# A change to a kernel

A Trainium2 kernel in raw Bass. Each change is traced through the code before it is run; then its result is given, and at the end why.

## The inputs

From the reference program:

~~~python
kernel_name = 'mk_gnn_ffn_d1_gnn_r32_0107b0'
~~~

The reference program's inputs, by name, type and shape:

~~~text
x: float32 [625, 256]
src: int32 [20000]
dst: int32 [20000]
L0_gnn_W0: float32 [512, 256]
L0_gnn_b0: float32 [256]
L0_gnn_W1: float32 [512, 256]
L0_gnn_b1: float32 [256]
L0_gnn_W2: float32 [512, 256]
L0_gnn_b2: float32 [256]
L0_gnn_Wf: float32 [1024, 256]
L0_gnn_bf: float32 [256]
L0_ffn_Wg: float32 [256, 8]
L0_ffn_bg: float32 [8]
L0_ffn_W1: float32 [8, 256, 512]
L0_ffn_b1: float32 [8, 512]
L0_ffn_W2: float32 [8, 512, 256]
L0_ffn_b2: float32 [8, 256]
~~~

## The kernel

This version passes the check below. Parts that the changes do not touch are left out, as marked.

~~~python
import concourse.bass as bass
from concourse import mybir
from contextlib import ExitStack
import numpy as np
NODES = 625
EDGES = 20000
D = 256
LEVELS = 3
EXPERTS = 8
HID = 512
EPS = 1e-5
P = 128
NT = -(-NODES // P)
# ... lines 14 to 19 stand in the diff
ET = EDGES // EP
EH = 2
EQ = ET // EH
assert EP * ET == EDGES and EQ * EH == ET and EQ <= P
CT = 4
UNITS = ET // CT
UNROLL = 8
# ... lines 27 to 30 left out
CHUNKS = UNROLL + 2 * (UNITS - UNROLL)
# ... lines 32 to 45 left out
AW = NPAD + WD
# ... lines 47 to 60 left out
def build(nc, x, src, dst, W, B, Wf, bf, Wg, bg, W1, b1, W2, b2, out):
# ... lines 62 to 65 left out
    AX = mybir.AxisListType
    ds = bass.ds
    ctx = ExitStack()
    with ctx:
        def sb(name, shape, dt, scope=ctx):
            return scope.enter_context(nc.sbuf_tensor(name, shape, dt))
        def sem(name):
            return ctx.enter_context(nc.semaphore(name))
# ... lines 74 to 77 left out
        x_sb = sb("x_sb", [P, NT, D], f32)
        x1_sb = sb("x1_sb", [P, NT, D], f32)
        ident = sb("ident", [P, P], f32)
        ones_sq = sb("ones_sq", [P, P], f32r)
# ... lines 82 to 85 left out
        std = sb("std", [P, NT], f32)
        rstd = sb("rstd", [P, NT], f32)
        var_eps = sb("var_eps", [P, NT], f32)
# ... lines 89 to 96 left out
        z0 = sb("z0", [P, KC, NPAD], f32, gnn)
# ... lines 98 to 103 left out
        w_stage = sb("w_stage", [P, 3, KC, D], f32, gnn)
        w_hi = sb("w_hi", [P, 2, KC, 3 * D], f32r, gnn)
        w_lo = sb("w_lo", [P, 2, KC, 3 * D], f32r, gnn)
        b_level = sb("b_level", [P, LEVELS - 1, D], f32, gnn)
        b0_col = sb("b0_col", [P, KC], f32, gnn)
        a_f = sb("a_f", [P, NT, AW], f32, gnn)
        a_hi = sb("a_hi", [P, NT, AW], f32r, gnn)
        cnt_f = sb("cnt_f", [P, NPAD], f32, gnn)
# ... lines 112 to 116 left out
        ys_hi = sb("ys_hi", [P, NT, D], f32r, gnn)
        ys_lo = sb("ys_lo", [P, NT, D], f32r, gnn)
        xn = x1_sb
        src_nat = sb("src_nat", [EQ, EH, EP], i32, gnn)
        dst_nat = sb("dst_nat", [EQ, EH, EP], i32, gnn)
# ... lines 122 to 124 left out
        edge_key = sb("edge_key", [EP, ET], f32, gnn)
        edge_rel = sb("edge_rel", [EP, 2, ET], i16, gnn)
        span = sb("span", [EQ, 2], f32, gnn)
        span_diag = sb("span_diag", [EQ, 2, EQ], f32, gnn)
# ... lines 129 to 196 left out
        bank = [ctx.enter_context(nc.psum_tensor(f"bank{i}", [P, 512], f32)) for i in range(2)]
        cnt_ps = ctx.enter_context(nc.psum_tensor("cnt_ps", [P, 1024], f32))
        bank += [cnt_ps[:, 0:512], cnt_ps[:, 512:1024]]
        bank += [ctx.enter_context(nc.psum_tensor("bank4", [P, 512], f32))]
        g_ps = [ctx.enter_context(nc.psum_tensor(f"g_ps{i}", [P, 512], f32)) for i in range(3)]
# ... lines 202 to 206 left out
        x_in = sem("x_in")
        small_in = sem("small_in")
        w_in = [sem(f"w_in{l}") for l in range(LEVELS + 1)]
# ... lines 210 to 215 left out
        w_split = sem("w_split")
# ... lines 217 to 224 left out
        span_ready = sem("span_ready")
        span_ps = sem("span_ps")
        span_read = sem("span_read")
        max_read = sem("max_read")
        edge_t_done = sem("edge_t_done")
        edge_col_done = sem("edge_col_done")
        edge_key_done = sem("edge_key_done")
        tables = sem("tables")
        base_ready = sem("base_ready")
# ... lines 234 to 239 stand in the diff
        gen_zeroed = sem("gen_zeroed")
        gen_base = sem("gen_base")
        gen_turn = sem("gen_turn")
# ... lines 243 to 250 left out
        var_ready = sem("var_ready")
        std_ready = sem("std_ready")
        rstd_ready = sem("rstd_ready")
        rstd_rough = sem("rstd_rough")
# ... lines 255 to 259 left out
        own0_ready = sem("own0_ready")
        own0_scaled = sem("own0_scaled")
        z0_ready = sem("z0_ready")
# ... lines 263 to 265 left out
        a_written = sem("a_written")
        meta_ready = sem("meta_ready")
        a_added = sem("a_added")
        cnt_done = sem("cnt_done")
        cnt_read = sem("cnt_read")
        rdeg_ready = sem("rdeg_ready")
        b0_in = sem("b0_in")
# ... lines 273 to 277 left out
        ys_ready = sem("ys_ready")
        z_done = sem("z_done")
# ... lines 280 to 309 left out
        x1_stored = sem("x1_stored")
# ... lines 311 to 313 left out
        HALVES = [(0, 3 * P), (3 * P, NPAD)]
        Z_OUT = [(h, c) for h in range(2) for c in range(KC)]
        def part(i):
            (h, c) = Z_OUT[i]
            return slice(HALVES[h][0], min(HALVES[h][1], USED)), c
        def xn_bank(i):
            (a, b) = HALVES[Z_OUT[i][0]]
            return (bank[2], bank[3], bank[4], g_ps[0])[i][:, 0:b - a]
# ... lines 322 to 327 stand in the diff
        def ys_bank(l, t):
            return bank[(4, 2, 3, 2, 3)[t] if l == 0 else (4, 2, 3)[t % 3]][:, 0:D]
        COLS = [slice(0, SPLIT), slice(SPLIT, NPAD)]
        def gather_ps(h):
            return (bank[0], g_ps[1])[h][:, 0:D].rearrange("p (k s) -> p k s", k=KC)
# ... lines 333 to 336 left out
        def experts_of(kind, a, b):
            _, ids = nc.values_load_multi_w_load_instructions(
# ... lines 339 to 370 left out
        def edge_cols(a):
            return bank[3 + a][0:EP, 0:ET].rearrange("p (j q) -> p q j", j=EH)
# ... lines 373 to 375 left out
        def _(sp):
            def load_weights(l):
                if l < LEVELS:
                    sp.dma_start(w_stage[:, 0:2, :, :],
                                 W[l].rearrange("(h k p) d -> p h k d", h=2, k=KC)).then_inc(w_in[l], 16)
                sp.dma_start(w_stage[:, 2, :, :],
                             Wf[l * D:(l + 1) * D, :].rearrange("(k p) d -> p k d", k=KC)).then_inc(w_in[l], 16)
            sp.dma_start(dst_nat[:], dst.rearrange("(q j e) -> q j e", j=EH, e=EP)).then_inc(dst_in, 16)
# ... lines 384 to 390 stand in the diff
            sp.dma_start(b0_col[:], B[0].rearrange("(k p) -> p k", k=KC), allow_slow_non_contiguous=True)\
                .then_inc(b0_in, 16)
            sp.dma_start(wg_sb[:], Wg.rearrange("(k p) e -> p k e", k=KC)).then_inc(ffn_w_in, 16)
            sp.dma_start(bg_bc[:], bg.partition_broadcast(P)).then_inc(ffn_w_in, 16)
            for e in range(EXPERTS):
# ... lines 396 to 402 stand in the diff
                    sp.wait_ge(ut_ready, 4)
                    sp.wait_ge(consts, 9)
                    for e in range(EXPERTS):
                        sp.dma_start(b1_bc[:, e, :], b1[e].partition_broadcast(P)).then_inc(b1_in, 16)
                    sp.dma_start(b2_bc[:], b2.rearrange("e d -> (e d)").partition_broadcast(P)
                                 .rearrange("p (e d) -> p e d", e=EXPERTS)).then_inc(b2_in, 16)
# ... lines 409 to 415 stand in the diff
            sp.dma_start(x2_rows[NPAD:, :], x2_f[:, 0, :]).then_inc(x2_stored, 16)
            sp.wait_ge(experts_ready, 2)
            more = pairs(sp)
            is_odd = odd_tile(sp)
            for h in range(2):
                sp.wait_ge(x_got[h], more * 16 + 16)
            sp.wait_ge(scattered, more * 32 + is_odd * 16 + FIXED * 16)
            sp.sem_inc(all_scattered, 1)
        @block.gpsimd
        def _(pool):
            n = [0]
            def chain(ins):
                n[0] += 1
                ins.then_inc(pool_chain, 1)
                pool.wait_ge(pool_chain, n[0])
            pool.memset(x_sb[:, NT - 1, :], 0.0).then_inc(x_zeroed, 1)
# ... lines 432 to 462 left out
            def split_weights(l):
                r = l % 2
                pool.wait_ge(w_in[l], 32 if l < LEVELS else 16)
                if l >= 2:
                    pool.wait_ge(z_done, 4 * (l - 1))
                    pool.wait_ge(g_added, l - 1)
                parts = [(2, w_stage[:, 2, :, :])]
                if l < LEVELS:
                    chain(pool.tensor_tensor(w_stage[:, 0, :, :], w_stage[:, 0, :, :], w_stage[:, 1, :, :], ALU.subtract))
                    parts = [(0, w_stage[:, 1, :, :]), (1, w_stage[:, 0, :, :]), (2, w_stage[:, 2, :, :])]
                for i, part in parts:
                    pool.tensor_copy(w_hi[:, r, :, i * D:(i + 1) * D], part).then_inc(pool_chain, 1)
                    n[0] += 1
                pool.wait_ge(pool_chain, n[0])
                for i, part in parts:
                    pool.tensor_tensor(w_lo[:, r, :, i * D:(i + 1) * D], part,
                                       w_hi[:, r, :, i * D:(i + 1) * D].bitcast(f32), ALU.subtract)\
                        .then_inc(pool_chain, 1)
                    n[0] += 1
                pool.wait_ge(pool_chain, n[0])
                pool.sem_inc(w_split, 1)
            pool.wait_ge(span_read, 2)
            pool.wait_ge(max_read, 2)
            pool.wait_ge(consts, 5)
            lo, hi = span_bc[0:1, 0, :], span_bc[0:1, 1, :]
            chain(pool.tensor_tensor(over[:], hi, limit[:], ALU.subtract))
            chain(pool.tensor_tensor(flags[:, 0:CHUNKS], over[:], lo, ALU.subtract))
            chain(pool.tensor_tensor(flags[:, CHUNKS:2 * CHUNKS - 2], hi[:, 0:CHUNKS - 2], lo[:, 2:], ALU.subtract))
            pool.tensor_scalar(flags[:, 2 * CHUNKS - 2:], lo[:, SPLIT_CHUNK:SPLIT_CHUNK + 2], -1.0,
                               float(SPLIT - 1), ALU.mult, ALU.add).then_inc(flagged, 1)
            pool.wait_ge(xn_ready, NT)
# ... lines 494 to 503 stand in the diff
            split_weights(3)
            pool.wait_ge(x1_ready, NT)
            small = dict(allow_small_or_imprecise_dtypes=True)
# ... lines 507 to 511 left out
            pool.affine_select(out=iota_e[:], in_=iota_e[:], compare_op=ALU.is_ge, fill=-1.0, base=NODES - 1,
# ... lines 513 to 526 left out
            def scatter(b, rows):
                pool.indirect_dma_start(
                    out=out, out_offset=bass.IndirectOffsetOnAxis(ap=rows, axis=0),
# ... lines 530 to 536 stand in the diff
                pool.wait_ge(y_ready, s + 1)
                scatter(s % 4, row_of[:, s:s + 1])
                if AHEAD + s < FIXED + 4:
# ... lines 540 to 564 left out
        def _(act):
# ... lines 566 to 569 left out
            def key_table(g):
                w = TURN_W[g]
                act.copy(turn_keys(g), count_key[:, :, 0:w].unsqueeze(3).broadcast_to((P, NT, w, CT)))\
                    .then_inc(tables, 1)
# ... lines 574 to 576 left out
            act.copy(edge_nat[:, 0, :, :], lo_nat[:]).then_inc(edge_nat_done, 1)
# ... lines 578 to 580 left out
            act.copy(edge_rel[:, 0, :].rearrange("p (q j) -> p q j", j=EH), edge_cols(0)).then_inc(edge_col_done, 1)
# ... lines 582 to 584 left out
            def chunk_starts(a):
                _, starts = nc.values_load_multi_w_load_instructions(
                    base_i[0:1, a:a + 8], engines=(mybir.EngineType.Activation,), min_val=0, max_val=NODES - 1,
                    skip_runtime_bounds_check_because="the least of a chunk's node numbers, which are below NODES")
                return starts
            def write_pair(g, a, starts):
                for k in (a, a + 1):
                    act.wait_ge(pane_done, k + 1)
                    if k >= 2:
                        act.wait_ge(a_written, k - 1)
                    act.copy((a_hi, a_f)[k % 2][:, :, ds(starts[k - a], TURN_W[g])],
                             pane(k).rearrange("p (n w) -> p n w", n=NT)).then_inc(a_written, 1)
            def write_chunks(g, a, b):
                for a in range(a, b, 8):
# ... lines 599 to 610 stand in the diff
            def w_upper(i):
                act.copy(w_hi[:, 0, :, i * D:(i + 1) * D], w_stage[:, (1, 0, 2)[i], :, :]).then_inc(w_hi_done, 1)
            def ht_upper(i):
                (h, c) = Z_OUT[i]
                act.wait_ge(xn_t_done, i + 1)
                a, b = HALVES[h]
                act.copy(ht_hi[:, c, a:b], xn_bank(i)).then_inc(ht_hi_done, 1)
            def own0_out(i):
                cols, c = part(i)
                act.wait_ge(own0_ps, i + 1)
                act.activation(z0[:, c, cols], own0_bank(i), ACT.Identity, bias=b0_col[:, c:c + 1])\
                    .then_inc(own0_ready, 1)
            def ys_upper(l, t):
                if l:
                    act.wait_ge(ys_f_ready, (l - 1) * NT + t + 1)
                    act.copy(ys_hi[:, t, :], ys_f[:, t, :]).then_inc(ys_hi_done, 1)
# ... lines 627 to 651 stand in the diff
                    write_pair(g, chunks_before(u) + 2 * j, starts[2 * j:2 * j + 2])
                return starts[4:]
# ... lines 654 to 677 stand in the diff
                    act.wait_ge(gen_written, turn * UNROLL + (c + 2))
                    act.wait_ge(gen_done, turn * UNROLL + (c + 1))
                    act.copy(a_f[:, :, ds(start, WD)], gen_pane(c)).then_inc(gen_written, 1)
            act.wait_ge(meta_ready, 1)
            with act.If(general(act) > 0):
                act.sem_inc(gen_written, 2)
                act.wait_ge(gen_ready, 1)
                with act.Fori(0, pass_count(act)) as v:
                    act.wait_ge(gen_base, v + 1)
                    act.sem_inc(pass_begun, 1)
# ... lines 688 to 693 stand in the diff
                    if l == 0:
                        act.wait_ge(z0_ready, i + 1)
                    else:
                        act.wait_ge(z_done, 4 * l + i + 1)
                    act.activation(ut_hi[:, c, cols], z0[:, c, cols] if l == 0 else z_bank(i), ACT.Relu)\
                        .then_inc(ut_hi_done, 1)
                if l < LEVELS - 1:
# ... lines 701 to 706 left out
            act.wait_ge(var_ready, 2)
            act.activation(std[:], var_eps[:], ACT.Sqrt).then_inc(std_ready, 1)
# ... lines 709 to 747 left out
        def _(dve):
# ... lines 749 to 754 left out
            def chain(ins):
                mark(ins)
                wait_marked()
# ... lines 758 to 769 left out
            def read_span(a, op, done):
                dve.tensor_reduce(span_bc[:, a, 0:UNROLL], span_cols(a)[:, 0:2 * UNROLL].rearrange("p (c h) -> p c h", h=2),
                                  AX.X, op).then_inc(done, 1)
                dve.tensor_copy(span_bc[:, a, UNROLL:], span_cols(a)[:, 2 * UNROLL:]).then_inc(done, 1)
# ... lines 774 to 780 left out
            dve.wait_ge(span_ps, 1)
# ... lines 782 to 788 left out
            def hot_pair(b):
                u, w = 2 * b, TURN_W[2 * b // UNROLL]
                if u >= RING:
                    dve.wait_ge(pane_done, chunks_before(u - RING + 2))
                rel = edge_rel[:, :, u * CT:(u + 2) * CT].rearrange("p a (c i) -> p a c i", i=CT)
                dve.tensor_tensor(hot_lo[:, u % RING:u % RING + 2, :, :],
                                  iota_lo[0:EP].unsqueeze(1).broadcast_to((EP, 2, P, CT)),
                                  rel[:, 0].unsqueeze(2).broadcast_to((EP, 2, P, CT)), ALU.is_equal)
                dve.tensor_tensor(hot_keys(u, 2),
                                  turn_keys(u // UNROLL)[0:EP].rearrange("p n w i -> p (n w) i").unsqueeze(1)
                                  .broadcast_to((EP, 2, NT * w, CT)),
                                  rel[:, 1].unsqueeze(2).broadcast_to((EP, 2, NT * w, CT)), ALU.is_equal)\
                    .then_inc(hot_made, 2)
            dve.wait_ge(tables, 2)
            dve.wait_ge(edge_col_done, 2)
# ... lines 804 to 815 stand in the diff
            for t in range(NT):
# ... lines 817 to 852 stand in the diff
            def ys_lower(l, t):
                dve.wait_ge(ys_hi_done, l * NT + t + 1)
                if l == 0:
                    dve.tensor_tensor(ys_lo[:, t, :], ys_bank(l, t), ys_hi[:, t, :].bitcast(f32),
                                      ALU.subtract).then_inc(ys_ready, 1)
                else:
                    dve.tensor_tensor(ys_lo[:, t, :], ys_f[:, t, :], ys_hi[:, t, :].bitcast(f32), ALU.subtract)\
                        .then_inc(ys_ready, 1)
            def ys_full(l, t):
                dve.wait_ge(ys_done, l * NT + t + 1)
                dve.scalar_tensor_tensor(ys_f[:, t, :], ys_bank(l, t), rdeg_col[:, t:t + 1], b_level[:, l - 1, :],
                                         ALU.mult, ALU.add).then_inc(ys_f_ready, 1)
            def add_halves(h, ready):
                dve.wait_ge(a_written, ready)
# ... lines 867 to 886 stand in the diff
                                  edge_key[:].rearrange("p (c i) -> p c i", i=CT),
                                  gen_span[0:EP, 0, :].unsqueeze(2).broadcast_to((EP, UNITS, CT)), ALU.subtract)
                dve.tensor_copy(gen_base_i, gen_span[0:1, 0, :]).then_inc(gen_base, 1)
# ... lines 890 to 904 left out
            with dve.If(general(dve) > 0):
# ... lines 906 to 911 left out
                dve.tensor_tensor(gen_width, gen_span[0:1, 1, :], gen_span[0:1, 0, :], ALU.subtract).then_inc(gen_step, 1)
                dve.wait_ge(gen_step, 5)
                dve.tensor_reduce(widest, gen_width, AX.X, ALU.max).then_inc(gen_step, 1)
# ... lines 915 to 917 left out
                dve.tensor_reduce(passes, needed, AX.X, ALU.add).then_inc(gen_step, 1)
                dve.wait_ge(gen_step, 8)
                dve.memset(a_f[:], 0.0).then_inc(gen_zeroed, 1)
# ... lines 921 to 923 left out
                dve.wait_ge(edge_key_done, 1)
                with dve.Fori(0, pass_count(dve)) as v:
# ... lines 926 to 931 left out
                        gen_hot_turn(v * TURNS + g, g)
                    dve.tensor_scalar(gen_span[:, 0, :], gen_span[:, 0, :], float(WD), float(NPAD),
# ... lines 934 to 950 stand in the diff
                dve.scalar_tensor_tensor(ut_lo[:, c, cols], z0[:, c, cols] if l == 0 else z_bank(i), 0.0,
# ... lines 952 to 969 stand in the diff
            dve.wait_ge(rdeg_ready, 1)
            dve.wait_ge(bf_added, 16)
            dve.wait_ge(small_in, 16 * (LEVELS - 1))
            dve.wait_ge(g_added, 1)
            for t in range(NT):
                dve.tensor_tensor(x1_sb[:, t, :], g_tile(t), x_sb[:, t, :], ALU.add).then_inc(x_added, 1)
            for l in range(1, LEVELS):
# ... lines 977 to 986 left out
            for t in range(NT):
                same_bank = [u for u in range(NT) if u // 2 == t // 2]
                dve.wait_ge(g_done, same_bank[-1] + 1)
                dve.scalar_tensor_tensor(x1_sb[:, t, :], g_tile(t), rdeg_col[:, t:t + 1], x1_sb[:, t, :],
                                         ALU.mult, ALU.add).then_inc(x1_ready, 1)
# ... lines 992 to 1133 left out
        def _(pe):
# ... lines 1135 to 1151 left out
            def ys_product(l, t):
                r, cols, o = l % 2, slice(t * P, (t + 1) * P), ys_bank(l, t)
                (hi, lo) = (ht_hi, ht_lo) if l == 0 else (ut_hi, ut_lo)
                for k in range(KC):
                    last = exact3(o, (hi[:, k, cols], lo[:, k, cols]),
                                  (w_hi[:, r, k, 0:D], w_lo[:, r, k, 0:D]), k == 0, k == KC - 1)
                last.then_inc(ys_done, 1)
            def own0_product(i):
                cols, c = part(i)
                m = slice(D + c * P, D + (c + 1) * P)
                for k in range(KC):
                    last = exact3(own0_bank(i), (w_hi[:, 0, k, m], w_lo[:, 0, k, m]),
                                  (ht_hi[:, k, cols], ht_lo[:, k, cols]), k == 0, k == KC - 1)
                last.then_inc(own0_ps, 1)
            def g_product(l, t, hi, lo, first=False):
                r, cols = l % 2, slice(t * P, (t + 1) * P)
# ... lines 1168 to 1172 left out
            def sum_unit(u):
                if u % 2 == 0:
                    pe.wait_ge(hot_made, u + 2)
                for k, i0, n_i in chunks_of(u):
                    if k >= PANES:
                        pe.wait_ge(a_written, k - PANES + 1)
                    for i in range(i0, i0 + n_i):
                        last = pe.matmul(pane(k), hot_lo[:, u % RING, :, i], hot_keys(u)[:, 0, :, i],
                                         start=i == i0, stop=i == i0 + n_i - 1, skip_group_check=True)
                    last.then_inc(pane_done, 1)
            def sum_turn(g):
                for u in range(g * UNROLL, (g + 1) * UNROLL):
                    sum_unit(u)
            for u in range(UNROLL // 2):
                sum_unit(u)
            pe.wait_ge(span_ready, 2)
            pe.matmul(span_cols(1), ones_sq[0:EQ, :].bitcast(f32), span_diag[:, 1, :], start=True, stop=True)\
                .then_inc(span_ps, 1)
# ... lines 1191 to 1203 stand in the diff
                    last = pe.transpose(xn_bank(i)[:, t * P - a:(t + 1) * P - a], xn[:, t, c * P:(c + 1) * P], ident[:])
                last.then_inc(xn_t_done, 1)
# ... lines 1206 to 1235 stand in the diff
                    pe.wait_ge(gen_written, turn * UNROLL + (c + 1))
                    if c % GRING == 0:
                        pe.wait_ge(gen_hot, turn * UNROLL + (c + GRING))
                    for i in range(CT):
                        last = pe.matmul(bank[c % 2][:, 0:NT * WD], hot_lo[:, c % GRING, :, i],
                                         gen_keys()[:, c % GRING, :, i], start=i == 0, stop=False, skip_group_check=True)
                    last.then_inc(gen_free, 1)
                    pe.wait_ge(gen_written, turn * UNROLL + (c + 2))
                    pe.matmul(gen_pane(c), ident[:], a_f[:, :, ds(start, WD)], start=False, stop=True,
                              skip_group_check=True).then_inc(gen_done, 1)
            pe.wait_ge(meta_ready, 1)
            is_general = general(pe)
            with pe.If(is_general > 0):
                pe.sem_inc(gen_free, GRING)
                pe.wait_ge(gen_ready, 1)
                with pe.Fori(0, pass_count(pe)) as v:
                    pe.wait_ge(gen_base, v + 1)
                    pe.sem_inc(pass_begun, 1)
# ... lines 1254 to 1282 stand in the diff
                    exact3(z_bank(i), (w_hi[:, l % 2, k, D + c * P:D + (c + 1) * P],
                                       w_lo[:, l % 2, k, D + c * P:D + (c + 1) * P]),
                           (ut_hi[:, k, cols], ut_lo[:, k, cols]), k == 0, False)
            def add_h(l):
                for t in range(NT):
                    step = g_product(l, t, ut_hi, ut_lo, l == 1)
# ... lines 1289 to 1298 stand in the diff
                    own_part(l, 1)
                    for t in range(NT):
                        if t == 1:
# ... lines 1302 to 1304 left out
                        ys_product(l, t)
                    pe.wait_ge(ys_f_ready, (l - 1) * NT + 3)
                    own_part(l, 3)
                    pe.wait_ge(x_added, NT)
                    add_h(l)
                    pe.wait_ge(ys_f_ready, l * NT)
# ... lines 1311 to 1331 stand in the diff
                g_product(LEVELS, t, ut_hi, ut_lo).then_inc(g_done, 1)
            pe.wait_ge(ffn_w_in, 16 * (2 + 2 * EXPERTS))
            for k in range(KC):
                last = pe.matmul(bank[2][:, 0:EXPERTS], ones_sq[:].bitcast(f32), wg_sb[:, k, :], start=k == 0,
                                 stop=k == KC - 1, skip_group_check=True)
# ... lines 1337 to 1342 left out
            def gate(t):
                pe.wait_ge(xc_t_ready, t + 1)
                o = bank[4][:, t * EXPERTS:(t + 1) * EXPERTS]
                for k in range(KC):
                    last = pe.matmul(o, xc_t[:, k, t * P:(t + 1) * P], wg_sb[:, k, :], start=k == 0, stop=k == KC - 1,
                                     skip_group_check=True)
# ... lines 1349 to 1363 left out
            pe.matmul(before, tri_bf[:], both_bf[:].rearrange("p t e -> p (t e)"), start=True, stop=False,
                      skip_group_check=True)
# ... lines 1366 to 1368 left out
            for t in range(NT):
                last = pe.matmul(total, ones_bf[:], both_bf[:, t, :], start=False, stop=t == NT - 1,
                                 skip_group_check=True)
# ... lines 1372 to 1461 left out
~~~

## The check

Each version is built for the chip and then run in the instruction-level simulator with its race detector on. The run must end, and the outputs must be finite and agree with the reference within bounds. A version can fail by a data race, a semaphore race, a deadlock, NaN or inf, wrong values, a read of memory that it has not written, or a refusal by the build. The simulator fills memory that was never written with NaN and refuses most reads of bytes that still belong to an earlier tile. The race detector takes semaphore waits and drains, with what follows from them, as order. Queue order serves between TensorE's matmuls and transposes, except in the row-tile case below; on another engine it does not order a compute instruction's write after an earlier compute instruction's read, whatever the distance. It also counts as data races, when nothing orders them, two engines on one PSUM bank and 32-partition quadrant, reads included; two matmuls from different row tiles of one tiling mode into one bank and quadrant; and two Pool instructions in which different Q7 cores both read or both write the same 16 partitions, the cores being counted from each operand's start partition. A wait on an engine's compute instruction covers its earlier compute instructions. Most reads of SBUF or PSUM bytes last written under another tensor's name are refused, padding included.

## Change 1, to the kernel above

~~~diff
--- before.py
+++ after.py
@@ -14,6 +14,7 @@
 NPAD = NT * P
 USED = NODES + NODES % 2
 LAST = NODES - (NT - 1) * P
+EVEN = LAST // 16 * 16
 KC = D // P
 HC = HID // P
 EP = 125
@@ -234,6 +235,8 @@
         a_zeroed = sem("a_zeroed")
         w_diffed = sem("w_diffed")
         w_hi_done = sem("w_hi_done")
+        w1_diffed = sem("w1_diffed")
+        w1_hi_done = sem("w1_hi_done")
         hot_made = sem("hot_made")
         pane_done = sem("pane_done")
         gen_ready = sem("gen_ready")
@@ -322,6 +325,12 @@
         def z_bank(i):
             cols, _ = part(i)
             return bank[i][:, 0:cols.stop - cols.start]
+        def z0_bank(i):
+            cols, _ = part(i)
+            return (bank[2], bank[3], bank[0], bank[1])[i][:, 0:cols.stop - cols.start]
+        def cnt_bank(h):
+            (a, b) = HALVES[h]
+            return g_ps[h][:, 0:b - a]
         def own0_bank(i):
             cols, _ = part(i)
             return (g_ps[0], bank[4])[i % 2][:, 0:cols.stop - cols.start]
@@ -384,7 +393,8 @@
             sp.dma_start(src_nat[:], src.rearrange("(q j e) -> q j e", j=EH, e=EP)).then_inc(src_in, 16)
             sp.wait_ge(x_zeroed, 1)
             sp.dma_start(x_sb[:, 0:NT - 1, :], x_rows).then_inc(x_in, 16)
-            sp.dma_start(x_sb[0:LAST, NT - 1, :], x[(NT - 1) * P:NODES, :]).then_inc(x_in, 16)
+            sp.dma_start(x_sb[0:EVEN, NT - 1, :], x[(NT - 1) * P:(NT - 1) * P + EVEN, :]).then_inc(x_in, 16)
+            sp.dma_start(x_sb[EVEN:LAST, NT - 1, :], x[(NT - 1) * P + EVEN:NODES, :]).then_inc(x_in, 16)
             load_weights(0)
             for l in range(1, LEVELS):
                 sp.dma_start(b_level[:, l - 1, :], B[l].partition_broadcast(P)).then_inc(small_in, 16)
@@ -396,7 +406,7 @@
                 sp.dma_start(w1_sb[:, e, :, :], W1[e].rearrange("(k p) h -> p k h", k=KC)).then_inc(ffn_w_in, 16)
                 sp.dma_start(w2_sb[:, e, :, :], W2[e].rearrange("(k p) d -> p k d", k=HC)).then_inc(ffn_w_in, 16)
             for l in range(1, LEVELS + 1):
-                sp.wait_ge(w_split, l)
+                sp.wait_ge(w_split, l + 1)
                 load_weights(l)
                 if l == 2:
                     sp.wait_ge(g_added, 1)
@@ -409,7 +419,8 @@
             sp.wait_ge(x1_ready, NT)
             sp.dma_start(out[0:(NT - 1) * P, :].rearrange("(t p) d -> p t d", p=P), x1_sb[:, 0:NT - 1, :])\
                 .then_inc(x1_stored, 16)
-            sp.dma_start(out[(NT - 1) * P:NODES, :], x1_sb[0:LAST, NT - 1, :]).then_inc(x1_stored, 16)
+            sp.dma_start(out[(NT - 1) * P:(NT - 1) * P + EVEN, :], x1_sb[0:EVEN, NT - 1, :]).then_inc(x1_stored, 16)
+            sp.dma_start(out[(NT - 1) * P + EVEN:NODES, :], x1_sb[EVEN:LAST, NT - 1, :]).then_inc(x1_stored, 16)
             sp.dma_start(out[SPARE:, :], x1_sb[:, 0, :]).then_inc(x1_stored, 16)
             sp.wait_ge(x2_f_done, NT)
             sp.dma_start(x2_rows[0:NPAD, :].rearrange("(t p) d -> p t d", p=P), x2_f[:]).then_inc(x2_stored, 16)
@@ -494,10 +505,19 @@
             pool.dma_start(x_sb[:], bf.unsqueeze(0).unsqueeze(0).broadcast_to((P, NT, D)), accum_op=ALU.add)\
                 .then_inc(bf_added, 16)
             pool.wait_ge(a_added, 2 * NT)
+            pool.wait_ge(w_in[1], 32)
+            pool.tensor_tensor(w_stage[:, 0, :, :], w_stage[:, 0, :, :], w_stage[:, 1, :, :], ALU.subtract)\
+                .then_inc(w1_diffed, 1)
+            for i, n_hi in ((0, 1), (1, 3), (2, 3)):
+                pool.wait_ge(w1_hi_done, n_hi)
+                if i == 1:
+                    pool.wait_ge(w1_diffed, 1)
+                last = pool.tensor_tensor(w_lo[:, 1, :, i * D:(i + 1) * D], w_stage[:, (1, 0, 2)[i], :, :],
+                                          w_hi[:, 1, :, i * D:(i + 1) * D].bitcast(f32), ALU.subtract)
+            last.then_inc(w_split, 1)
             pool.iota(iota_key.rearrange("p (n w) i -> p n w i", n=NT),
                       pattern=[[KEY, NT], [1, WD], [0, CT]], base=0, channel_multiplier=0,
                       allow_small_or_imprecise_dtypes=True).then_inc(consts, 1)
-            split_weights(1)
             split_weights(2)
             pool.iota(iota_pos[:], pattern=[[1, P], [0, 2 * NT]], base=0, channel_multiplier=0,
                       allow_small_or_imprecise_dtypes=True).then_inc(pos_ready, 1)
@@ -530,7 +550,7 @@
                     in_=y_sb[:, b, :], in_offset=None, compute_op=ALU.add).then_inc(scattered, 16)
             for s in range(2, AHEAD):
                 gather(s, row_of[:, s:s + 1])
-            pool.wait_ge(x1_stored, 48)
+            pool.wait_ge(x1_stored, 64)
             for s in range(FIXED):
                 if s:
                     pool.wait_ge(scattered, s * 16)
@@ -599,12 +619,6 @@
                     starts = chunk_starts(a)
                     for k in range(a, a + 8, 2):
                         write_pair(g, k, starts[k - a:k - a + 2])
-            write_chunks(0, 0, 8)
-            key_table(2)
-            act.wait_ge(edge_col_done, 3)
-            act.copy(edge_key[:].rearrange("p (q j) -> p q j", j=EH), edge_cols(1)).then_inc(edge_key_done, 1)
-            act.wait_ge(var_ready, 1)
-            act.activation(std[:], var_eps[:], ACT.Sqrt).then_inc(std_ready, 1)
             def xn_row(t):
                 act.activation(xn[:, t, :], x_sb[:, t, :], ACT.Identity, bias=shift[:, t:t + 1], scale=rstd[:, t:t + 1])\
                     .then_inc(xn_ready, 1)
@@ -627,25 +641,45 @@
                     return
                 act.wait_ge(ys_done, t + 1)
                 act.copy(ys_hi[:, t, :], ys_bank(l, t)).then_inc(ys_hi_done, 1)
-            write_chunks(1, 8, 16)
+            starts = chunk_starts(0)
+            write_pair(0, 0, starts[0:2])
+            write_pair(0, 2, starts[2:4])
+            act.wait_ge(var_ready, 1)
+            act.activation(std[:], var_eps[:], ACT.Sqrt).then_inc(std_ready, 1)
+            write_pair(0, 4, starts[4:6])
+            key_table(2)
+            write_pair(0, 6, starts[6:8])
+            act.wait_ge(edge_col_done, 3)
+            act.copy(edge_key[:].rearrange("p (q j) -> p q j", j=EH), edge_cols(1)).then_inc(edge_key_done, 1)
+            act.wait_ge(w_in[0], 32)
+            w_upper(0)
+            starts = chunk_starts(8)
+            for j in range(4):
+                write_pair(1, 8 + 2 * j, starts[2 * j:2 * j + 2])
+            starts = chunk_starts(16)
+            write_pair(1, 16, starts[0:2])
             act.wait_ge(rstd_ready, 1)
-            xn_row(0)
-            starts = chunk_starts(16)
-            for j in range(4):
-                write_pair(1, 16 + 2 * j, starts[2 * j:2 * j + 2])
-                xn_row(1 + j)
+            for t in range(NT):
+                xn_row(t)
+                if t == 1:
+                    write_pair(1, 18, starts[2:4])
+                if t == 3:
+                    write_pair(1, 20, starts[4:6])
             key_table(3)
             act.wait_ge(w_diffed, 1)
+            w_upper(1)
+            write_pair(1, 22, starts[6:8])
             starts = chunk_starts(24)
-            for j in range(4):
-                write_pair(2, 24 + 2 * j, starts[2 * j:2 * j + 2])
-                if j < 3:
-                    w_upper(j)
+            write_pair(2, 24, starts[0:2])
+            ht_upper(0)
+            write_pair(2, 26, starts[2:4])
+            ht_upper(1)
+            w_upper(2)
+            write_pair(2, 28, starts[4:6])
+            ht_upper(2)
+            write_pair(2, 30, starts[6:8])
+            ht_upper(3)
             key_table(4)
-            starts = chunk_starts(32)
-            for j in range(4):
-                write_pair(2, 32 + 2 * j, starts[2 * j:2 * j + 2])
-                ht_upper(j)
             def write_units(g, u):
                 starts = chunk_starts(chunks_before(u))
                 for j in range(2):
@@ -654,24 +688,31 @@
             def write_rest(g, u, starts):
                 for j in range(2):
                     write_pair(g, chunks_before(u) + 2 * j, starts[2 * j:2 * j + 2])
+            rest = write_units(2, 20)
+            ys_upper(0, 0)
+            write_rest(2, 22, rest)
+            ys_upper(0, 1)
+            act.wait_ge(b0_in, 16)
             rest = write_units(3, 24)
+            ys_upper(0, 2)
             write_rest(3, 26, rest)
-            ys_upper(0, 0)
+            own0_out(0)
             rest = write_units(3, 28)
-            act.wait_ge(b0_in, 16)
-            ys_upper(0, 1)
-            own0_out(0)
+            ys_upper(0, 3)
             write_rest(3, 30, rest)
-            ys_upper(0, 2)
+            own0_out(1)
             rest = write_units(4, 32)
-            own0_out(1)
-            ys_upper(0, 3)
+            ys_upper(0, 4)
             write_rest(4, 34, rest)
             own0_out(2)
             rest = write_units(4, 36)
-            ys_upper(0, 4)
+            own0_out(3)
             write_rest(4, 38, rest)
-            own0_out(3)
+            def w1_upper(i):
+                act.copy(w_hi[:, 1, :, i * D:(i + 1) * D], w_stage[:, (1, 0, 2)[i], :, :]).then_inc(w1_hi_done, 1)
+            act.wait_ge(w_in[1], 32)
+            w1_upper(0)
+            w1_upper(2)
             def gen_write_turn(turn, g):
                 for c in range(UNROLL):
                     start = gen_start(act, g * UNROLL + c)
@@ -688,6 +729,11 @@
                     with act.Fori(0, TURNS) as g:
                         gen_write_turn(v * TURNS + g, g)
                 act.drain().then_inc(gen_complete, 1)
+            act.wait_ge(cnt_done, 1)
+            for h, (a, b) in enumerate(HALVES):
+                act.copy(cnt_f[:, a:b], cnt_bank(h)).then_inc(cnt_read, 1)
+            act.wait_ge(w1_diffed, 1)
+            w1_upper(1)
             for l in range(LEVELS):
                 for i in range(4):
                     cols, c = part(i)
@@ -804,12 +850,7 @@
             hot_pair(0)
             relative_keys(UNROLL * CT, UNROLL, CHUNKS)
             hot_pair(1)
-            chain(dve.tensor_reduce(span[:, 1:2], dst_nat[:], AX.XY, ALU.max))
-            dve.tensor_scalar(span_diag[:, 1, :], ident[0:EQ, 0:EQ], span[:, 1:2], None, ALU.mult)\
-                .then_inc(span_ready, 1)
-            hot_pair(2)
-            hot_pair(3)
-            dve.wait_ge(x_in, 32)
+            dve.wait_ge(x_in, 48)
             for t in range(NT):
                 last = dve.bn_stats(stats[:, t, :], x_sb[:, t, :])
             chain(last)
@@ -817,36 +858,47 @@
                 last = dve.bn_aggr(mv[:, t, :], stats[:, t, :])
             chain(last)
             dve.tensor_scalar(var_eps[:], mv[:, :, 1], EPS, None, ALU.add).then_inc(var_ready, 1)
+            chain(dve.tensor_reduce(span[:, 1:2], dst_nat[:], AX.XY, ALU.max))
+            dve.tensor_scalar(span_diag[:, 1, :], ident[0:EQ, 0:EQ], span[:, 1:2], None, ALU.mult)\
+                .then_inc(span_ready, 1)
+            hot_pair(2)
+            dve.wait_ge(std_ready, 1)
+            dve.reciprocal(rstd[:], std[:]).then_inc(rstd_rough, 1)
+            hot_pair(3)
+            dve.wait_ge(span_ps, 2)
+            read_span(1, ALU.max, max_read)
             dve.wait_ge(tables, 3)
             dve.wait_ge(edge_col_done, 3)
             hot_pair(4)
-            dve.wait_ge(std_ready, 1)
-            dve.reciprocal(rstd[:], std[:]).then_inc(rstd_rough, 1)
-            dve.wait_ge(span_ps, 2)
-            read_span(1, ALU.max, max_read)
-            hot_pair(5)
-            hot_pair(6)
             dve.wait_ge(w_in[0], 32)
             dve.tensor_tensor(w_stage[:, 0, :, :], w_stage[:, 0, :, :], w_stage[:, 1, :, :], ALU.subtract)\
                 .then_inc(w_diffed, 1)
-            hot_pair(7)
-            dve.wait_ge(tables, 4)
-            hot_pair(8)
-            hot_pair(9)
-            hot_pair(10)
-            for i in range(3):
+            hot_pair(5)
+            hot_pair(6)
+            def w_lower(i):
                 dve.wait_ge(w_hi_done, i + 1)
-                last = dve.tensor_tensor(w_lo[:, 0, :, i * D:(i + 1) * D], w_stage[:, (1, 0, 2)[i], :, :],
+                return dve.tensor_tensor(w_lo[:, 0, :, i * D:(i + 1) * D], w_stage[:, (1, 0, 2)[i], :, :],
                                          w_hi[:, 0, :, i * D:(i + 1) * D].bitcast(f32), ALU.subtract)
-            last.then_inc(w_split, 1)
-            hot_pair(11)
-            dve.wait_ge(tables, 5)
-            hot_pair(12)
-            for i in range(4):
+            def ht_lower(i):
                 (a, b), c = HALVES[Z_OUT[i][0]], Z_OUT[i][1]
                 dve.wait_ge(ht_hi_done, i + 1)
                 dve.tensor_tensor(ht_lo[:, c, a:b], xn_bank(i), ht_hi[:, c, a:b].bitcast(f32),
                                   ALU.subtract).then_inc(ht_ready, 1)
+            hot_pair(7)
+            dve.wait_ge(tables, 4)
+            w_lower(0)
+            hot_pair(8)
+            hot_pair(9)
+            w_lower(1).then_inc(w_split, 1)
+            ht_lower(0)
+            ht_lower(1)
+            hot_pair(10)
+            ht_lower(2)
+            ht_lower(3)
+            hot_pair(11)
+            dve.wait_ge(tables, 5)
+            hot_pair(12)
+            w_lower(2).then_inc(w_split, 1)
             dve.wait_ge(flagged, 1)
             chain(dve.tensor_reduce(meta[:], flags[:], AX.X, ALU.max))
             dve.tensor_scalar(meta_i[:], meta[:], 0.0, None, ALU.is_ge).then_inc(meta_ready, 1)
@@ -867,20 +919,20 @@
                 for u in range(NT):
                     dve.tensor_tensor(a_hi[:, u, COLS[h]], a_hi[:, u, COLS[h]].bitcast(f32), a_f[:, u, COLS[h]],
                                       ALU.add).then_inc(a_added, 1)
+            ys_lower(0, 0)
             hot_pair(13)
+            ys_lower(0, 1)
             hot_pair(14)
+            ys_lower(0, 2)
             hot_pair(15)
-            ys_lower(0, 0)
             dve.wait_ge(tables, 6)
             hot_pair(16)
-            ys_lower(0, 1)
+            ys_lower(0, 3)
             hot_pair(17)
-            ys_lower(0, 2)
             add_halves(0, SPLIT_CHUNK)
             hot_pair(18)
-            ys_lower(0, 3)
+            ys_lower(0, 4)
             hot_pair(19)
-            ys_lower(0, 4)
             add_halves(1, CHUNKS)
             def gen_windows():
                 dve.tensor_tensor(edge_rel[:, 1, :].rearrange("p (c i) -> p c i", i=CT),
@@ -934,17 +986,16 @@
                                       ALU.add, ALU.min).then_inc(gen_moved, 1)
                     dve.wait_ge(gen_moved, v + 1)
             dve.wait_ge(cnt_done, 1)
-            dve.tensor_copy(cnt_f[:], cnt_ps[:, 0:NPAD]).then_inc(cnt_read, 1)
-            dve.wait_ge(cnt_read, 1)
             def scale_own0(i):
                 cols, c = part(i)
                 dve.wait_ge(own0_ready, i + 1)
-                dve.tensor_tensor(z0[:, c, cols], z0[:, c, cols], cnt_f[:, cols], ALU.mult).then_inc(own0_scaled, 1)
+                dve.tensor_tensor(z0[:, c, cols], z0[:, c, cols],
+                                  cnt_bank(Z_OUT[i][0])[:, 0:cols.stop - cols.start], ALU.mult).then_inc(own0_scaled, 1)
             def add_gathered(i):
                 cols, c = part(i)
                 dve.wait_ge(own0_scaled, i + 1)
                 dve.wait_ge(z_done, i + 1)
-                dve.tensor_tensor(z0[:, c, cols], z0[:, c, cols], z_bank(i), ALU.add).then_inc(z0_ready, 1)
+                dve.tensor_tensor(z0[:, c, cols], z0[:, c, cols], z0_bank(i), ALU.add).then_inc(z0_ready, 1)
             def ut_lower(l, i):
                 cols, c = part(i)
                 dve.wait_ge(ut_hi_done, 4 * l + i + 1)
@@ -952,18 +1003,17 @@
                                          ut_hi[:, c, cols].bitcast(f32), ALU.max, ALU.subtract).then_inc(ut_ready, 1)
             for i in range(4):
                 scale_own0(i)
-            add_gathered(0)
+            for i in range(4):
+                add_gathered(i)
+            ut_lower(0, 0)
+            ut_lower(0, 1)
+            dve.wait_ge(cnt_read, 2)
             mark(dve.tensor_tensor(diag[:], cnt_f[:].rearrange("p (t m) -> p t m", t=NT),
                                    ident[:].unsqueeze(1).broadcast_to((P, NT, P)), ALU.mult))
-            add_gathered(1)
-            ut_lower(0, 0)
-            ut_lower(0, 1)
-            add_gathered(2)
+            ut_lower(0, 2)
+            ut_lower(0, 3)
             wait_marked()
             mark(dve.tensor_reduce(deg_col[:], diag[:], AX.X, ALU.add))
-            add_gathered(3)
-            ut_lower(0, 2)
-            ut_lower(0, 3)
             wait_marked()
             chain(dve.tensor_scalar(deg_col[:], deg_col[:], 1.0, None, ALU.max))
             dve.reciprocal(rdeg_col[:], deg_col[:]).then_inc(rdeg_ready, 1)
@@ -1191,13 +1241,12 @@
             for u in range(UNROLL // 2, UNROLL):
                 sum_unit(u)
             sum_turn(1)
-            for u in range(16, 20):
-                sum_unit(u)
             pe.wait_ge(span_read, 2)
             pe.wait_ge(max_read, 2)
             pe.wait_ge(edge_col_done, 3)
             pe.wait_ge(edge_key_done, 1)
-            for i, (h, c) in enumerate(Z_OUT):
+            def xn_transposes(i):
+                h, c = Z_OUT[i]
                 a, b = HALVES[h]
                 for t in range(a // P, b // P):
                     pe.wait_ge(xn_ready, t + 1)
@@ -1206,30 +1255,58 @@
             def sum_pair(u):
                 sum_unit(u)
                 sum_unit(u + 1)
-            for u in range(20, 28, 2):
-                sum_pair(u)
+            sum_pair(16)
+            xn_transposes(0)
+            xn_transposes(1)
+            sum_pair(18)
+            xn_transposes(2)
+            xn_transposes(3)
+            sum_pair(20)
             pe.wait_ge(w_split, 1)
             pe.wait_ge(ht_ready, 4)
             ys_product(0, 0)
+            sum_pair(22)
+            ys_product(0, 1)
+            sum_pair(24)
+            ys_product(0, 2)
+            sum_pair(26)
+            own0_product(0)
             sum_pair(28)
-            ys_product(0, 1)
-            own0_product(0)
-            sum_pair(30)
-            ys_product(0, 2)
-            sum_pair(32)
-            pe.wait_ge(ys_ready, 1)
-            own0_product(1)
             pe.wait_ge(ys_ready, 2)
             ys_product(0, 3)
+            sum_pair(30)
+            own0_product(1)
+            sum_pair(32)
+            pe.wait_ge(ys_ready, 3)
+            ys_product(0, 4)
             sum_pair(34)
             pe.wait_ge(own0_ready, 1)
             own0_product(2)
             sum_pair(36)
-            pe.wait_ge(ys_ready, 3)
-            ys_product(0, 4)
-            sum_pair(38)
             pe.wait_ge(own0_ready, 2)
             own0_product(3)
+            def degrees(h, ones, a_t):
+                cols = slice(*HALVES[h])
+                for u in range(NT):
+                    pe.wait_ge(a_added, h * NT + u + 1)
+                    yield pe.matmul(cnt_bank(h), ones, a_t[:, u, cols], start=u == 0, stop=u == NT - 1,
+                                    skip_group_check=True)
+            def gathered_sum(o, i, y_parts, a_t, first):
+                cols, c = part(i)
+                m = slice(c * P, (c + 1) * P)
+                for u in range(NT):
+                    for y in y_parts:
+                        step = pe.matmul(o, y[:, u, m], a_t[:, u, cols],
+                                         start=first and u == 0 and y is y_parts[0],
+                                         stop=u == NT - 1 and y is y_parts[-1], skip_group_check=True)
+                return step
+            pe.wait_ge(own0_ready, 3)
+            for _ in degrees(0, ones_sq[:], a_hi):
+                pass
+            pe.wait_ge(ys_ready, NT)
+            gathered_sum(z0_bank(0), 0, [ys_hi, ys_lo], a_hi, True)
+            sum_pair(38)
+            gathered_sum(z0_bank(1), 1, [ys_hi, ys_lo], a_hi, True)
             def gen_sum_turn(turn, g):
                 for c in range(UNROLL):
                     start = gen_start(pe, g * UNROLL + c)
@@ -1254,29 +1331,17 @@
                     with pe.Fori(0, TURNS) as g:
                         gen_sum_turn(v * TURNS + g, g)
                 pe.wait_ge(gen_complete, 1)
-            pe.wait_ge(ys_ready, NT)
-            parts = [slice(0, 512), slice(512, NPAD)]
-            def degrees(ones, a_t):
-                for u in range(NT):
-                    pe.wait_ge(a_added, NT + u + 1)
-                    for cols in parts:
-                        last = pe.matmul(cnt_ps[:, cols], ones, a_t[:, u, cols], start=u == 0, stop=u == NT - 1,
-                                         skip_group_check=True)
+            pe.wait_ge(a_written, CHUNKS)
+            with pe.If(is_general > 0):
+                for h in range(2):
+                    for last in degrees(h, ones_sq[:].bitcast(f32), a_f):
+                        pass
                 last.then_inc(cnt_done, 1)
-            with pe.If(is_general > 0):
-                degrees(ones_sq[:].bitcast(f32), a_f)
             with pe.Else():
-                degrees(ones_sq[:], a_hi)
-            pe.wait_ge(a_written, CHUNKS)
-            def gathered_sum(i, y_parts, a_t, first):
-                cols, c = part(i)
-                m = slice(c * P, (c + 1) * P)
-                for u in range(NT):
-                    for y in y_parts:
-                        step = pe.matmul(z_bank(i), y[:, u, m], a_t[:, u, cols],
-                                         start=first and u == 0 and y is y_parts[0],
-                                         stop=u == NT - 1 and y is y_parts[-1], skip_group_check=True)
-                step.then_inc(z_done, 1)
+                for u, last in enumerate(degrees(1, ones_sq[:], a_hi)):
+                    if u == 0:
+                        last.then_inc(z_done, 2)
+                last.then_inc(cnt_done, 1)
             def own_part(l, i):
                 cols, c = part(i)
                 for k in range(KC):
@@ -1289,10 +1354,8 @@
                 step.then_inc(g_added, 1)
             def level_sums(l, y_parts, a_t):
                 if l == 0:
-                    for i in range(4):
-                        if i == 2:
-                            pe.wait_ge(cnt_read, 1)
-                        gathered_sum(i, y_parts, a_t, True)
+                    for i in range(0 if a_t is a_f else 2, 4):
+                        gathered_sum(z0_bank(i), i, y_parts, a_t, True).then_inc(z_done, 1)
                 else:
                     pe.wait_ge(ut_ready, 4 * (l - 1) + 2)
                     own_part(l, 0)
@@ -1311,21 +1374,23 @@
                     own_part(l, 2)
                     pe.wait_ge(ys_ready, (l + 1) * NT)
                     for i in range(4):
-                        gathered_sum(i, y_parts, a_t, False)
+                        gathered_sum(z_bank(i), i, y_parts, a_t, False).then_inc(z_done, 1)
             for l in range(LEVELS):
                 if l:
-                    pe.wait_ge(w_split, l + 1)
+                    pe.wait_ge(w_split, l + 2)
                 with pe.If(is_general > 0):
                     level_sums(l, [ys_hi[:].bitcast(f32), ys_lo[:].bitcast(f32)], a_f)
                 with pe.Else():
                     level_sums(l, [ys_hi, ys_lo], a_hi)
                 if l == 0:
+                    pe.wait_ge(w_split, 2)
                     pe.wait_ge(u_zeroed, 2)
-                    pe.wait_ge(own0_ready, 4)
+                    pe.wait_ge(cnt_read, 2)
+                    pe.wait_ge(own0_scaled, 4)
                     for t in range(NT):
                         last = g_product(0, t, ht_hi, ht_lo, True)
                     last.then_inc(g_added, 1)
-            pe.wait_ge(w_split, LEVELS + 1)
+            pe.wait_ge(w_split, LEVELS + 2)
             for t in range(NT):
                 if t in (0, 3):
                     pe.wait_ge(ut_ready, 4 * LEVELS - (0 if t else 2))
~~~

### Trace

1. The diff in order.
 - Constant EVEN = 113 // 16 * 16 = 112. Semaphores w1_diffed and w1_hi_done.
 - z0_bank: bank[2], bank[3], bank[0], bank[1]. cnt_bank(h): g_ps[0] (384 columns), g_ps[1] (256).
 - SP: the last x tile and its store split in two; weight loads wait on w_split l + 1.
 - Pool: level-1 split written out, with ACT making w_hi; x1_stored threshold 64.
 - ACT: new order of write_pair, w_upper, xn_row, ht_upper, ys_upper, own0_out; new w1_upper and two cnt_f copies.
 - DVE: statistics moved up, w_lower/ht_lower spread out, cnt_f copy removed, scale_own0 reads cnt_bank, add_gathered reads z0_bank, diag waits on cnt_read 2.
 - PE: transposes, products and unit sums reordered; degrees(0) and two gathered sums hoisted; thresholds on w_split, cnt_read, own0_scaled.

2. Do the split transfers cover the rows and counts? Rows 512..623 land on partitions 0..111, and row 624 on partition 112. That makes three x_in increments, 48, which DVE waits for. The stores are four, 64, which Pool waits for. Closed.

3. Can w_split be met by the wrong increment? DVE increments after w_lower(1) and w_lower(2), giving 1 and 2. `sp.wait_ge(w_split, l + 1)` releases load 1 at 2. Pool's level-1 split needs w_in[1], so its increment is the third; levels 2 and 3 make 4 and 5, and LEVELS + 2 = 5. The two writers are ordered through the load. At w_split 1, w_lower(0) is also covered, being earlier on DVE; ys_product reads columns 0:D and own0_product D:2D, both complete. g_product(0), which reads 2D:3D, comes after `pe.wait_ge(w_split, 2)`. Closed.

4. Is w_stage overwritten early? Load 1 needs w_lower(2), which waits for w_hi_done 3, so all ACT reads are past. In level 1, ACT issues parts 0 and 2, then 1 after w1_diffed; Pool waits 1, 3, 3. Load 2 needs Pool's final increment. Closed.

5. Do the PSUM reuses on PE hold? ys uses banks 4, 2, 3, 2, 3. ys_product(0, 3) on bank[2] waits for ys_ready 2, and ys_product(0, 4) on bank[3] for ys_ready 3. own0_product(1) on bank[4] follows the ys_ready 2 wait. own0_product(2) on g_ps[0] waits for own0_ready 1, own0_product(3) for own0_ready 2, and degrees(0) on g_ps[0] for own0_ready 3. Gathers 0 and 1 on bank[2] and bank[3] follow `pe.wait_ge(ys_ready, NT)`. The first transposes of bank[2], bank[3], bank[4] and g_ps[0] are consumed by ht_ready 4. Closed.

6. Does the new ordering stall? Middle trip: DVE runs hot_pair(9), w_lower(1), ht_lower(0). ACT's ht_upper(0) needs xn_transposes(0), which PE issues after sum_pair(16), and that needs only hot_pair(8). Late trip: hot_pair(18) follows add_halves(0, SPLIT_CHUNK). The old DVE order put that add before hot_pair(18) too, so SPLIT_CHUNK is at most chunks_before(36) = 8 + 2 * 28 = 64. ACT writes chunks 60..63 in write_rest(4, 34), before own0_out(2), and PE makes units 34 and 35 before needing own0_ready 1. The last pair, 38, needs hot_pair(19), which follows ys_lower(0, 4), and its copy precedes on ACT. The common path closes without a cycle.

7. The general path: iota_key now comes after Pool's `w1_hi_done` wait of 3, and ACT supplies the third increment only after its general block. Whether the DVE general block waits for iota_key lies in left-out lines, as does whether the inputs take that branch. This stays possible only.

8. Does degrees(0) read complete columns? It reads a_hi columns 0:384 after a_added 1..5, which cover 0:SPLIT. SPLIT's value is left out. Columns from 384 upward are written later; this is sound if SPLIT is at least 384. Open, and not used.

9. Does key_table(2) overwrite keys still in use? It now follows chunks 0..5 instead of 0..7, while hot_pair(3) still reads turn 0. turn_keys' slot layout is left out. The old key_table(4) already followed chunk 31 with turn 2 unfinished, which two alternating slots would not have survived; more slots are suggested. Open, but weakened.

10. Who reads the count banks? PE ends the fast branch with `last.then_inc(cnt_done, 1)`. ACT then runs `act.wait_ge(cnt_done, 1)` and `act.copy(cnt_f[:, a:b], cnt_bank(h)).then_inc(cnt_read, 1)`: h = 0 reads g_ps[0], h = 1 reads g_ps[1]. DVE runs `dve.wait_ge(cnt_done, 1)` and then scale_own0(0), whose tensor_tensor takes `cnt_bank(Z_OUT[i][0])[:, 0:cols.stop - cols.start]`. Z_OUT is (0,0), (0,1), (1,0), (1,1), so i = 0 and 1 read g_ps[0], and i = 2 and 3 read g_ps[1]. All 128 partitions are read on both sides. One PSUM input on DVE is itself legal.

11. Does any wait put those two readers in order? scale_own0(i) also waits for `own0_ready, i + 1`; these four increments come from own0_out, all earlier on ACT than the cnt_f copies, so they order nothing against the copies. `dve.wait_ge(cnt_read, 2)` stands after scale_own0, add_gathered and two ut_lower calls, too late. In the other direction, ACT waits for nothing from own0_scaled before copying; its first later DVE wait, z0_ready, follows the copies. Both engines are released by the same cnt_done. The Trainium skill's PSUM page says that two engines on one bank and quadrant at once raise a collision, ScalarE read with VectorE read included, and the detector counts reads. The old code had only DVE read the counts.

12. Is the later reuse safe? PE waits for cnt_read 2 and own0_scaled 4 before g_product writes the g_ps banks. That orders PE after each reader, but not the readers with each other.

13. Weighing: the unordered ACT and DVE reads of g_ps[0] (and g_ps[1]) occur on every run, in either branch that finishes cnt_done. The points of steps 7 to 9 depend on lines left out. The forecast is a data race reported as a PSUM bank conflict between the cnt_f copy and scale_own0.

Verdict before the run: it fails with a data race (chance of passing: 5 in 100).

### Result

The version failed with a data race.

~~~text
PsumBankConflict: PSUM bank conflict (core 0): DVE READ(g_ps0) and the earlier Activation READ(g_ps0) both use PSUM bank 5, partitions 0-31, and nothing orders them: the earlier instruction is Activation instruction #108 and engine DVE is only synchronized with Activation instructions through #105.
Prior Instruction I-1410 : ACT TensorCopy wait:S[cnt_done]>=1 out=[dt.float32@cnt_f_set:[[640, 128], [1, 384]]] in=[dt.float32@g_ps0_set:[[512, 128], [1, 384]]]  update:S[cnt_read]++1
Current Instruction I-1858 : DVE TensorTensor wait:S[own0_ready]>=1 out=[dt.float32@z0_set:[[1280, 128], [1, 384]]] in=[dt.float32@z0_set:[[1280, 128], [1, 384]], dt.float32@g_ps0_set:[[512, 128], [1, 384]]] op=AluOpType.mult  update:S[own0_scaled]++1
~~~

## Trying a fix

Steps 10 and 11 found it: Activation's h = 0 copy into `cnt_f` (I-1410, wait `cnt_done`) and DVE's scale_own0(0) (I-1858, wait `own0_ready`) both read g_ps0, bank 5. Making each copy wait for its half's own0_scaled counts orders both banks and keeps DVE's direct PSUM read.

~~~diff
--- before.py
+++ after.py
@@ -732,4 +732,5 @@
             act.wait_ge(cnt_done, 1)
             for h, (a, b) in enumerate(HALVES):
+                act.wait_ge(own0_scaled, 2 * h + 2)
                 act.copy(cnt_f[:, a:b], cnt_bank(h)).then_inc(cnt_read, 1)
             act.wait_ge(w1_diffed, 1)
~~~

Counts 2 and 4 put the copies of g_ps[0] and g_ps[1] after the DVE reads of the same bank. DVE's scaling needs only cnt_done and own0_ready, both supplied before the copies, and its cnt_read wait comes later, so no cycle closes. PE already waits for both readers before reuse. The remaining risk is a fault hidden behind this one, in the later level-0 work or in left-out lines. Chance of passing: 82 in 100.

The patched version passed the check.

The run confirms that nothing in the patched version trips the check; it was not run on a chip. The patch cures the fault: the waits at 2 and 4 order the two readers of each bank, g_ps[1] included. It gives up some overlap: the h = 1 copy can no longer run beside the scaling of g_ps[0], though those banks differ. No further place to mend shows in the printed lines.

## Why change 1 failed

The rule comes from the PSUM page and the check: two engines that read one bank and quadrant need an order between them. Before the change DVE alone read the counts, copied them into `cnt_f` and scaled from SBUF. On a chip, the page measured overlapping ScalarE and VectorE reads raising `PSUM_COLLISION`, with mostly wrong data; that these two overlap there is likely, not run.

The trace in hindsight. Steps 10 and 11 decided it, and both hold. The message names the pair on g_ps[0]; the pair on g_ps[1] that step 13 adds follows from the same lines, though no message names it. Recounted and as stated: EVEN 112, x_in 48, stores 64, `w_split` 5, chunk bound 64. Step 6 leaves out a wait where it says that `sum_pair(16)` needs only hot_pair(8): `sum_unit` also waits on `a_written` where `k >= PANES`, and the value of PANES is left out; the patched run ended, so no deadlock followed on its path. Steps 7, 8 and 9 rested on left-out lines. The patch leaves the places of steps 8 and 9 untouched and puts its two waits ahead of the third `w1_hi_done` increment of step 7; the patched version passed, so no fault was detected there on the run's path. Whether the run took the general branch is not shown, so step 7's doubt stays open for it; there the try's "no cycle closes" rests on the left-out lines of the DVE general block, which comes before the scaling.

To carry over. When a change lets two engines access the same PSUM bank and quadrant, two reads included, look for waits that put one access after the other, directly or through another engine; a producer semaphore on which both wait orders neither against the other.
